# A change to a kernel

A Trainium2 kernel in raw Bass. Each change is traced through the code before it is run; then its result is given, and at the end why.

## The inputs

The reference program's inputs, by name, type and shape:

~~~text
x: float32 [16, 128, 160, 160]
L0_conv_proj_w: float32 [64, 128]
L0_conv_dw1_w3: float32 [64, 1, 3, 3]
L0_conv_dw1_b3: float32 [64]
L0_conv_dw1_w5: float32 [64, 1, 5, 5]
L0_conv_dw1_b5: float32 [64]
L0_conv_dw2_w7: float32 [64, 1, 7, 7]
L0_conv_dw2_b7: float32 [64]
L0_conv_dw2_w9: float32 [64, 1, 9, 9]
L0_conv_dw2_b9: float32 [64]
L0_conv_dw2_w11: float32 [64, 1, 11, 11]
L0_conv_dw2_b11: float32 [64]
L0_conv_att1_w: float32 [2, 64]
L0_conv_att1_b: float32 [2]
L0_conv_att2_w: float32 [3, 64]
L0_conv_att2_b: float32 [3]
L0_conv_sp_w: float32 [2, 2, 7, 7]
L0_conv_sp_b: float32 [2]
~~~

## The kernel

This version passes the check below. Parts that the changes do not touch are left out, as marked.

~~~python
from contextlib import ExitStack
import concourse.bass as bass
from concourse import mybir
ALU = mybir.AluOpType
ACT = mybir.ActivationFunctionType
AX = mybir.AxisListType
F32 = mybir.dt.float32
I32 = mybir.dt.int32
H = W = 160
PIX = H * W
C, C2 = 128, 64
K1 = (3, 5)
K2 = (7, 9, 11)
Q1 = 4
RIN1, ROUT1 = 32, 28
NB1 = 6
# ... lines 17 to 21 left out
G = 4
NG = C2 // G
WH = W // 2
FW = 16
# ... lines 26 to 32 stand in the diff
NPHS = (5, 4)
SL = 270
SLO = 243
TY, TJ = 23, 20
WS2 = 360
SHIFTS = ((0, 0), (-1, 0), (1, 0), (0, 1), (-1, 1), (1, 1))
NT = 27
NU2 = 5
ROWS2 = 18
NU1 = 16
PX1 = 80
# ... lines 44 to 53 stand in the diff
AFTER_LAST.update({g: () for g in range(12, 16)})
def conv_block(nc, x, proj_w, w1, b1, w2, b2, att1_w, att1_b, att2_w, att2_b, sp_w, sp_b, out):
    B = x.shape[0]
    ctx = ExitStack()
    with ctx:
        def sb(name, shape, dt=F32):
            return ctx.enter_context(nc.sbuf_tensor(name, shape, dt))
        def sem(name):
            return ctx.enter_context(nc.semaphore(name))
# ... lines 63 to 71 left out
        nat_d = dram("nat_d", (B, H, W, C2))
        strip_d = dram("strip_d", (3, BK, 54, 30 * C2))
        map1_d = dram("map1_d", (B, 2, 168, W))
        map2_d = dram("map2_d", (B, 2, 168, W))
        gate_d = dram("gate_d", (B, 168, W))
        X = sb("X", [128, NB1, TO1, C2])
# ... lines 78 to 98 stand in the diff
        Lc = L[:, :].rearrange("p (n c) -> p n c", c=C2)
        ident = sb("ident", [128, 128])
        wsp = sb("wsp", [128, 7, 128])
        minc = sb("minc", [128, 4, W + 6])
        M1 = MM[:, 0:492].rearrange("p (m z) -> p m z", m=2)
        M2 = MM[:, 492:978].rearrange("p (m z) -> p m z", m=2)
        M2a = MM[:, 978:1464].rearrange("p (m z) -> p m z", m=2)
# ... lines 106 to 109 left out
        projt = sb("projt", [C, C2])
# ... lines 111 to 134 left out
        psB = [ctx.enter_context(nc.psum_tensor(f"psB{i}", [128, 512], F32)) for i in range(2)]
        psC = [ctx.enter_context(nc.psum_tensor(f"psC{i}", [128, 512], F32)) for i in range(4)]
# ... lines 137 to 148 left out
        s_ones = sem("s_ones")
        pad2_done = sem("pad2_done")
# ... lines 151 to 157 stand in the diff
        xc_ready = sem("xc_ready")
        turn_mm = sem("turn_mm")
# ... lines 160 to 172 left out
        conv1_mm = sem("conv1_mm")
        conv1_evac = sem("conv1_evac")
        red1_steps = sem("red1_steps")
        nat1_ready = sem("nat1_ready")
        map1_stored = sem("map1_stored")
        att1_stored = sem("att1_stored")
# ... lines 179 to 181 left out
        w2_doubled = sem("w2_doubled")
        bin_ready = sem("bin_ready")
# ... lines 184 to 189 stand in the diff
        map2_stored = sem("map2_stored")
        min_loaded = sem("min_loaded")
# ... lines 192 to 196 left out
        g1_loaded = sem("g1_loaded")
# ... lines 198 to 203 left out
        f2_add = sem("f2_add")
        xf_loaded = [sem(f"xf_loaded{i}") for i in range(2)]
        out2_stored = [sem(f"out2_stored{i}") for i in range(2)]
# ... lines 207 to 217 stand in the diff
            if isinstance(value, int) and value <= 0:
                return
            eng.wait_ge(s, value)
        def wait_alone(eng, s, value):
            if isinstance(value, int) and value <= 0:
                return
            eng.wait_ge(s, value)
            eng.sem_inc(waits_met)
        def repeat(eng, lo, hi, body, written=0):
            for i in range(lo, min(lo + written, hi)):
                body(i)
            if lo + written < hi:
                with eng.Fori(lo + written, hi) as i:
                    body(i)
        class Turn:
            def __init__(self, s):
# ... lines 234 to 238 left out
                if fixed and s == B + 1:
                    self.n = B - 1
                self.also = fixed and s == B
                self.after = AFTER_LAST if fixed and s == B + 1 else AFTER
# ... lines 243 to 248 stand in the diff
            with eng.Fori(4, B - 1) as s:
                body(Turn(s))
            for s in range(B - 1, B + 2):
                body(Turn(s))
        def neg_step(ap, count):
            return bass.AP(ap.tensor, ap.offset, [list(ap.ap[0]), [-1, count]])
# ... lines 255 to 267 stand in the diff
            return ((0, 48), (48, 6 if r == 0 else 5))
# ... lines 269 to 274 stand in the diff
                    kk = w.shape[2] * w.shape[3]
                    src = w.rearrange("c a h w -> c (a h w)")
                    sp.dma_start(wnat[:, o:o + kk], src).then_inc(s_wnat, 16)
                    if n < 2:
                        sp.dma_start(wn1[:, o:o + kk], src).then_inc(s_wnat, 16)
                    o += kk
                sp.dma_start(spw[:, :], bass.AP(sp_w.tensor, sp_w.offset, [[196, 1], [1, 196]])).then_inc(s_wnat, 16)
                sp.dma_start(projt[:, :], proj_w.rearrange("o c -> c o")).then_inc(s_wnat, 16)
                sp.dma_start(a1t[:, :], att1_w.rearrange("o c -> c o")).then_inc(s_wnat, 16)
                sp.dma_start(a2t[:, :], att2_w.rearrange("o c -> c o")).then_inc(s_wnat, 16)
                for v in range(2):
                    sp.dma_start(b1n[:, v:v + 1], bass.AP(b1[v].tensor, 0, [[1, C2], [1, 1]])).then_inc(s_wnat, 16)
                for v in range(3):
                    sp.dma_start(b2n[:, v:v + 1], bass.AP(b2[v].tensor, 0, [[1, C2], [1, 1]])).then_inc(s_wnat, 16)
                sp.dma_start(attb[:, 0:2], bass.AP(att1_b.tensor, 0, [[2, 1], [1, 2]])).then_inc(s_wnat, 16)
                sp.dma_start(attb[:, 2:5], bass.AP(att2_b.tensor, 0, [[3, 1], [1, 3]])).then_inc(s_wnat, 16)
# ... lines 291 to 349 left out
            def load_gate(m):
# ... lines 351 to 354 left out
                for cg in range(2):
                    for k in range(3):
                        n = 10 if (cg, k) == (1, 2) else 30
                        src = bass.AP(gate_d.tensor, m * (168 * W) + 90 * cg + 30 * k, [[18 * W, BR], [W, 18], [1, n]])
                        dst = Gt[k:NT:3, 540 * cg:540 * cg + 540].rearrange("p (r j) -> p r j", j=30)[:, :, 0:n]
                        sp.dma_start(dst, src).then_inc(g2_loaded, 16)
            def land(s, bc):
                for p, po, r, lo, hi in ((0, 0, 0, 0, 192), (1, 0, 0, 192, 320), (1, 128, 1, 0, 64), (2, 0, 1, 64, 256)):
                    src = bass.AP(strip_d.tensor, (p * BK + bc) * 54 * 1920 + po, [[192, PB], [6 * 1920, BR], [1, hi - lo]])
                    sp.dma_start(Lc[64 * r:64 * r + PB].rearrange("p (n f) c -> p n (f c)", f=5)[:, BR * bc:BR * bc + BR, lo:hi],
                                 src).then_inc(landed, 16)
            def store_att1(s):
                wait_alone(sp, conv1_evac, 32 * (s + 1))
                for b in range(NB1):
                    n = min(ROUT1, H - ROUT1 * b)
                    for k in range(Q1):
# ... lines 371 to 381 stand in the diff
                        f0 = s * (PIX * C2) + (p + 3 * p0) * W * C2
                        for do, fo, strips, run in ((54 * 1920, 15 * C2, 4, 1920), (15 * C2, 0, 1, 960), (5 * 54 * 1920, 135 * C2, 1, 1600)):
                            mid = [[54 * 1920, strips]] if strips > 1 else []
                            mid2 = [[1920, strips]] if strips > 1 else []
                            sp.dma_start(bass.AP(strip_d.tensor, d0 + do, [[1920, n]] + mid + [[1, run]]),
                                         bass.AP(nat_d.tensor, f0 + fo, [[3 * W * C2, n]] + mid2 + [[1, run]])).then_inc(strip_stored, 16)
            def load_g1(m):
                wait_alone(sp, pr_ready, 16 * m)
                sp.dma_start(G1[:, :, :, :].rearrange("p u r j -> p (u r) j"),
                             bass.AP(gate_d.tensor, m * (168 * W), [[10, PX1], [800, 32], [1, 10]])).then_inc(g1_loaded, 16)
            def turn(t):
                s, m = t.s, t.m
                if t.two:
# ... lines 395 to 404 left out
                    for u in range(NU2):
# ... lines 406 to 408 left out
                        if u < 3:
                            wait_alone(sp, out2_stored[u % 2], xf_count(m, u))
# ... lines 411 to 418 left out
                if t.new:
                    store_att1(s)
# ... lines 421 to 432 stand in the diff
            nc.gpsimd.memset(RA[0:C2, 0:4664], 0.0).then_inc(s_memset, 1)
            nc.gpsimd.memset(minc[:, :, :], 0.0)
            nc.gpsimd.memset(RE[:, 0:2 * W], 0.0).then_inc(x_zeroed, 1)
# ... lines 436 to 443 left out
            nc.gpsimd.affine_select(mask[:, 16:18], mask[:, 16:18], [[0, 2]], ALU.is_ge, 0.0, base=23,
                                    channel_multiplier=-1).then_inc(s_memset, 1)
# ... lines 446 to 476 stand in the diff
            def zero(dst, parts, times, n):
                pool.dma_start(dst, view(minc[0:parts, :, :], 0, [[0, times], [1, n]])).then_inc(s_zeroed, 16)
# ... lines 479 to 497 left out
            def store_map1(s):
                wait_alone(pool, nat1_ready, s + 1)
                for m in range(2):
                    v = nat1[64 + 32 * m:64 + 32 * m + 28, :].rearrange("p (b w) -> p b w", w=W)
                    d = map1_d[s, m, 3:3 + 140, :].rearrange("(b i) w -> i b w", i=ROUT1)
# ... lines 503 to 547 stand in the diff
                if isinstance(s, int) and s == 0:
# ... lines 549 to 555 stand in the diff
                if t.conv2:
# ... lines 557 to 569 left out
                elif t.conv2:
# ... lines 571 to 573 left out
                    repeat(pool, 1, 8, pairs)
                if t.conv2:
                    wait_alone(pool, w2_doubled, 32 * (k + 1))
                if t.new:
# ... lines 578 to 584 stand in the diff
        def _(act):
# ... lines 586 to 594 left out
            def drain(s, f, n):
                act.wait_ge(proj_mm, n + 1)
                wait(act, turn_mm, n - XCR + 1)
                nc.scalar.activation(xc[f % XCR], psA[f % 2][:, :], ACT.Identity).then_inc(xc_ready, 1)
            def evac_proj(s, f, n):
                b, k = divmod(f, NF)
                act.wait_ge(turn_mm, n + 1)
                dst = X[:, b, 0:T1, :].rearrange("p (v t) c -> p t v c", v=2)[:, 4 * k:4 * k + 4, :, :]
                nc.scalar.activation(dst, psB[f % 2][:, :].rearrange("p (t v c) -> p t v c", t=4, v=2),
                                     ACT.Identity).then_inc(proj_evac, 1)
            def project(s):
                n0 = NFS * s
                if isinstance(s, int) and s == 0:
                    act.wait_ge(pads_stored, 16 * 5)
                drain(s, 0, n0)
# ... lines 610 to 615 stand in the diff
            def load_w1(pair, v1):
# ... lines 617 to 656 left out
            def turn(t):
# ... lines 658 to 701 left out
                if t.conv2:
                    wait_alone(act, landed, LND * (k + 1))
                    bring(0, 0)
                    def groups(h, more=True):
# ... lines 706 to 718 left out
        def _(pe):
            pe.wait_ge(s_wnat, 16 * 21)
            def project(s, b, k):
                n = (s * NB1 + b) * NF + k
                if k == 0:
                    wait_x(pe, s, b)
                    if b == 0 or b == NB1 - 1:
                        pe.wait_ge(x_zeroed, 2 * s + (1 if b == 0 else 2))
                wait(pe, xc_ready, n - 1)
# ... lines 728 to 734 stand in the diff
                n = s * NFS + f
# ... lines 736 to 740 left out
            def turn_map2(m):
                wait_alone(pe, red2_steps, 2 * (m + 1))
# ... lines 743 to 750 left out
            def project_all(t):
                s = t.s
                if isinstance(s, int) and s == 0:
                    pe.wait_ge(ident_ready, 1)
                wait_alone(pe, conv1_evac, 32 * s)
# ... lines 756 to 762 stand in the diff
                    if f == MAPS_AFTER and t.two:
# ... lines 764 to 806 left out
            def finish2(m, u):
                wait_alone(pe, att2_gated, NU2 * m + u + 1)
                for t9 in range(9):
                    t = 9 * u + t9
                    p, k = divmod(t9, 3)
                    if t >= 2:
                        wait_alone(pe, f2_add, 45 * m + t - 1)
                    for f in range(3):
                        q = 9 * p + 3 * f + k
                        slot = 2 * NT * u + 2 * q
# ... lines 817 to 829 stand in the diff
                wait_alone(pe, bin_ready, 16 * k + g + 1)
                src = binf[q].rearrange("p (c f k b) -> p c f k b", c=G, f=5, k=BK)
                for p in range(2):
                    wait_alone(pe, w2_doubled, 32 * k + 4 * h + 2 * q + p + 1)
                    wait_alone(pe, conv2_evac, k * 32 + 2 * g + p - 1)
                    for ch in range(2):
                        for n, (dr, dc) in enumerate(SHIFTS):
                            a, b = max(0, -dr), min(BR, BR - dr)
                            z = 180 * dc + 60 * (1 - dr)
                            for r in range(2):
                                nf = NPHS[r]
                                for cg in range(2):
                                    kk = 3 - (dc if cg == 1 else 0)
                                    o = psC[2 * p + r][64 * cg:64 * cg + PB, ch * nf * 27:(ch + 1) * nf * 27].rearrange(
                                        "p (f k b) -> p f k b", f=nf, k=3)
                                    rows = slice(64 * r, 64 * r + PB + 1)
                                    ins = nc.tensor.matmul(o[:, :, 0:kk, a:b], w2t[2 * q + p][rows, ch, z:z + PB],
                                                           src[rows, 2 * p + ch, 0:nf, 3 * cg + dc:3 * cg + dc + kk, a + dr:b + dr],
                                                           start=(n == 0), stop=(n == 5), skip_group_check=True)
                    ins.then_inc(conv2_mm, 1)
            def turn(t):
                s, m, n, k = t.s, t.m, t.n, t.k
                if t.new:
                    project_all(t)
                    route(t)
                    pe.wait_ge(idx_ready, s + 1)
# ... lines 856 to 862 stand in the diff
                        for hf in range(2):
                            spatial(m, hf)
                pieces, halves = 0, 0
                for g in range(NG):
# ... lines 867 to 869 left out
                    for what, u in t.after[g]:
                        if what == "f1" and t.one:
                            if t.two:
                                wait_alone(pe, f2_add, 45 * m + 9 * halves)
                                if halves == 0 and pieces > 0:
# ... lines 875 to 885 stand in the diff
                                finish2(m, u)
                                halves += 1
                if t.conv2:
# ... lines 889 to 891 left out
                    def groups(h):
                        for q in range(2):
                            conv2(k, 2 * h + q, q, h)
                    if t.also:
# ... lines 896 to 902 stand in the diff
        @block.vector
        def _(dve):
# ... lines 905 to 910 left out
            for v, k in enumerate(K1):
                e = (5 - k) // 2
                for kh in range(k):
                    src = wnat[:, o + kh * k + k - 1:o + kh * k + k]
# ... lines 915 to 926 left out
            for v, k in enumerate(K2):
                e = (11 - k) // 2
                for a in range(k):
                    src = wnat[:, o + a * k + k - 1:o + a * k + k]
# ... lines 931 to 934 left out
            for v in range(3):
                src = view(pad2[:, v, :, :].rearrange("p y z -> p (y z)"), 19, [[-1, TJ], [29, TY], [1, CC]])
# ... lines 937 to 946 stand in the diff
                    nc.vector.tensor_reduce(stats[:, r0:r0 + 2, 0], xs[:, i0:i0 + 2, :], AX.X, ALU.add)
                    nc.vector.tensor_copy(stats[:, r0:r0 + 2, 1:3], xs[:, i0:i0 + 2, 0:2])
                    nc.vector.tensor_copy(stats[:, r0:r0 + 2, 3:5], xs[:, i0:i0 + 2, W - 2:W])
                nc.vector.tensor_reduce(part[:, b, 2:4], xs[:, own, 0:2].rearrange("p i w -> p w i"), AX.X, ALU.add)
                nc.vector.tensor_reduce(part[:, b, 4:6], xs[:, own, W - 2:W].rearrange("p i w -> p w i"), AX.X, ALU.add)
                nc.vector.tensor_reduce(part[:, b, 0:1], xs[:, own, :], AX.XY, ALU.add).then_inc(x_summed, 1)
            def stats_total(s):
                dve.wait_ge(x_summed, NB1 * (s + 1))
                nc.vector.tensor_reduce(stats[:, 0, 1:5], part[:, :, 2:6].rearrange("p b k -> p k b"), AX.X, ALU.add)
                nc.vector.tensor_reduce(stats[:, 0, 0:1], part[:, :, 0], AX.X, ALU.add).then_inc(stats_ready, 1)
# ... lines 957 to 1010 left out
            def reduce1(s):
                dve.wait_ge(conv1_evac, 32 * (s + 1))
                src = X[:, :, :, :].rearrange("p b t c -> p (b t) c")
                nc.vector.tensor_reduce(M1[:, 0, :], src, AX.X, ALU.add)
                nc.vector.tensor_reduce(M1[:, 1, :], src, AX.X, ALU.max).then_inc(red1_steps, 1)
            def spread1(s):
                dve.wait_ge(red1_steps, s + 1)
                wait_alone(dve, map1_stored, 64 * s)
                for m in range(2):
                    a = M1[:, m, :].rearrange("p (b t) -> p b t", t=TO1)
                    d = nat1[64 + 32 * m:64 + 32 * m + ROUT1, :].rearrange("p (b t k) -> p b t k", b=NB1, k=Q1)
                    for k in range(Q1):
# ... lines 1023 to 1041 stand in the diff
                    dve.wait_ge(map2_mm, 6 * m + e + 1)
                    if e == 0:
                        wait_alone(dve, map2_stored, MP2 * m)
                    for cg in range(2):
                        src = view(psC[e % 4][0:NT, :], 64 * cg, [[124, 3], [CC, RR], [1, CC]])
# ... lines 1047 to 1050 left out
            def combine(m):
# ... lines 1052 to 1054 left out
                nc.vector.tensor_tensor(minc[0:48, :, px], m1[0:48, :, :], minc[0:48, :, px], ALU.add).then_inc(min_steps, 1)
                dve.wait_ge(min_steps, 3 * m + 2)
                nc.vector.tensor_scalar(minc[0:48, :, px], minc[0:48, :, px], 1.0 / C, None, ALU.mult).then_inc(min_steps, 1)
# ... lines 1058 to 1068 left out
            def take_gate(m):
                dve.wait_ge(g2_mm, m + 1)
                for cg in range(2):
                    rows = slice(64 * cg, 64 * cg + PB)
                    for par in range(2):
                        dst = G2s[rows, :].rearrange("p (u f k t) -> p f u k t", u=NU2, k=3, t=2)[:, :, 0:NU2 - par, :, par]
                        src = psB[0][rows, 0:9 * NT].rearrange("p (f b k) -> p f b k", f=9, k=3)[:, :, par:BR:2, :]
# ... lines 1076 to 1083 left out
            def finish2(m, u):
                q = u % 2
                rows = slice(0, 128 if u < 4 else 64)
                dve.wait_ge(xf_loaded[q], xf_count(m, u))
                for t9 in range(9):
# ... lines 1089 to 1092 left out
                    def add(g0, ng, c0, n, f):
# ... lines 1094 to 1100 left out
                    else:
                        add(0, 1, 0, CC, 3)
                        add(1, 1, 0, 3, 3)
                        ins = add(1, 1, 3, 1, 1)
# ... lines 1105 to 1122 stand in the diff
                if t.two:
                    spread2(m)
                if t.new:
# ... lines 1126 to 1133 left out
                    route_indices(s)
                if t.two:
# ... lines 1136 to 1142 stand in the diff
                        if what == "f1" and t.one:
                            finish1(n, u)
                            if u < NU1 - 2:
                                gate1(n, u + 2)
                        if what != "f1" and t.two:
                            if what == "gt":
# ... lines 1149 to 1151 left out
                                if not t.new and not t.conv2:
                                    wait_alone(dve, g1_loaded, 16 * (n + 1))
# ... lines 1154 to 1165 left out
                if t.also:
                    wait_alone(dve, g1_loaded, 16 * (n + 2))
                    for u in range(2):
                        gate1(n + 1, u)
                    for u in range(NU1):
# ... lines 1171 to 1181 stand in the diff
                    spread1(s)
            for b in range(2):
# ... lines 1184 to 1207 left out
~~~

## The check

Each version is built for the chip and then run in the instruction-level simulator with its race detector on. The run must end, and the outputs must be finite and agree with the reference within bounds. A version can fail by a data race, a semaphore race, a deadlock, NaN or inf, wrong values, a read of memory that it has not written, or a refusal by the build. The simulator fills memory that was never written with NaN and refuses most reads of bytes that still belong to an earlier tile. The race detector takes semaphore waits and drains, with what follows from them, as order. Queue order serves between TensorE's matmuls and transposes, except in the row-tile case below; on another engine it does not order a compute instruction's write after an earlier compute instruction's read, whatever the distance. It also counts as data races, when nothing orders them, two engines on one PSUM bank and 32-partition quadrant, reads included; two matmuls from different row tiles of one tiling mode into one bank and quadrant; and two Pool instructions in which different Q7 cores both read or both write the same 16 partitions, the cores being counted from each operand's start partition. A wait on an engine's compute instruction covers its earlier compute instructions. Most reads of SBUF or PSUM bytes last written under another tensor's name are refused, padding included.

## Change 1, to the kernel above

~~~diff
--- before.py
+++ after.py
@@ -26,7 +26,7 @@
 NF = WH // FW
 NFS = NB1 * NF
 XCR = 3
-MAPS_AFTER = 5
+MAPS_AFTER = 8
 RR, CC = 6, 10
 PB = RR * CC
 BR, BK = 9, 6
@@ -44,10 +44,10 @@
 SPB = 40
 W1B = 5
 MEAN_STEPS, ROUTE_STEPS = 17, 30
-AFTER = {0: (("f1", 0),), 1: (("gt", 0), ("f1", 1)), 2: (("f2", 0), ("f1", 2)), 3: (("f2", 1), ("f1", 3)),
-         4: (("f2", 2), ("f1", 4)), 5: (("f2", 3), ("f1", 5)), 6: (("f2", 4), ("f1", 6)),
-         7: (("f1", 7),), 8: (("f1", 8),), 9: (("f1", 9),), 10: (("f1", 10),),
-         11: (("f1", 11),), 12: (("f1", 12), ("f1", 13)), 13: (("f1", 14),), 14: (("f1", 15),), 15: ()}
+EARLY = 6
+AFTER = {0: (("f1", 6),), 1: (("gt", 0), ("f1", 7)), 2: (("f2", 0),), 3: (("f2", 1), ("f1", 8)),
+         4: (("f2", 2),), 5: (("f2", 3), ("f1", 9)), 6: (("f2", 4),), 7: (("f1", 10),), 8: (("f1", 11),),
+         9: (("f1", 12),), 10: (("f1", 13),), 11: (("f1", 14),), 12: (("f1", 15),), 13: (), 14: (), 15: ()}
 AFTER_LAST = {0: (("gt", 0), ("f1", 0), ("f2", 0)), 1: (("f1", 1), ("f1", 2), ("f2", 1)), 2: (("f1", 3), ("f1", 4), ("f2", 2)),
               3: (("f1", 5), ("f1", 6), ("f2", 3)), 4: (("f1", 7), ("f1", 8), ("f2", 4))}
 AFTER_LAST.update({g: (("f1", g + 4),) for g in range(5, 12)})
@@ -78,21 +78,24 @@
         L = sb("L", [128, SL * C2])
         RX = sb("RX", [128, 15680])
         RA, RE, RO, RS = RX[:, 0:5120], RX[:, 5120:10240], RX[:, 10240:15360], RX[:, 15360:15680]
-        xsb = [t.rearrange("p (i w) -> p i w", w=W) for t in (RE, RO)]
+        Xf = X[:, :, :, :].rearrange("p b t c -> p (b t c)")
+        xbuf = [t.rearrange("p (i w) -> p i w", w=W) for t in (RE, RO, Xf[:, 10496:15616])]
+        XBUF, XNTH, XPER = (0, 1, 2, 0, 1, 0), (1, 1, 1, 2, 2, 3), (3, 2, 1)
+        xsb = [xbuf[q] for q in XBUF]
         w2t = [RA[:, 720 * j:720 * j + 720].rearrange("p (c z) -> p c z", c=2) for j in range(4)]
         binf = [RA[:, 2880 + 1080 * q:2880 + 1080 * q + 1080] for q in range(2)]
         xc = [RA[:, 512 * q:512 * q + 512] for q in range(XCR)]
         Mt = RA[0:NT, 1536:3696].rearrange("p (m z) -> p m z", m=2)
         nat1 = RA[:, 1536:2496]
         m1 = RA[:, 3696:4336].rearrange("p (b w) -> p b w", b=4)
-        Xf = X[:, :, :, :].rearrange("p b t c -> p (b t c)")
-        at = [[t[0:PX1, 1280 * q:1280 * q + 1280].rearrange("p (r j c) -> p r j c", r=2, j=10) for q in range(2)] for t in (RA, Xf)]
-        pr = [[t[0:PX1, 2560 + 1280 * q:2560 + 1280 * q + 1280] for q in range(2)] for t in (RA, Xf)]
+        XE = Xf[:, 2624:10144]
+        at = [[t[0:PX1, 1280 * q:1280 * q + 1280].rearrange("p (r j c) -> p r j c", r=2, j=10) for q in range(2)] for t in (RA, XE)]
+        pr = [[t[0:PX1, 2560 + 1280 * q:2560 + 1280 * q + 1280] for q in range(2)] for t in (RA, XE)]
         xf = [RE[:, 0:ROWS2 * W], RO[:, 0:ROWS2 * W]]
         MM = sb("MM", [128, 1464])
         w1t = [t.rearrange("p (c z) -> p c z", c=2) for t in [RE[:, 2880 + 704 * j:2880 + 704 * j + 704] for j in range(3)]
                + [MM[:, 704 * j:704 * j + 704] for j in range(2)]]
-        xa = [[t[:, 800 * q:800 * q + 800] for q in range(3)] for t in (RX[:, 13120:15520], Xf[:, 5120:7520])]
+        xa = [[t[:, 800 * q:800 * q + 800] for q in range(3)] for t in (RX[:, 13120:15520], XE[:, 5120:7520])]
         sg = RO[64:64 + SPB, 0:1280].rearrange("p (o n) -> p o n", o=2)
         Gt = RO[0:NT, 0:1080]
         Gp = RO[0:NT, 1080:2232].rearrange("p (f z) -> p f z", f=9)
@@ -151,7 +154,7 @@
         psum_set = sem("psum_set")
         ident_zero = sem("ident_zero")
         ident_ready = sem("ident_ready")
-        x_loaded = [sem(f"x_loaded{i}") for i in range(2)]
+        x_loaded = [sem(f"x_loaded{i}") for i in range(3)]
         x_zeroed = sem("x_zeroed")
         x_summed = sem("x_summed")
         proj_mm = sem("proj_mm")
@@ -184,6 +187,7 @@
         conv2_mm = sem("conv2_mm")
         conv2_evac = sem("conv2_evac")
         red2_parts = sem("red2_parts")
+        red2_joined = sem("red2_joined")
         red2_steps = sem("red2_steps")
         map2_mm = sem("map2_mm")
         map2_evac = sem("map2_evac")
@@ -207,11 +211,13 @@
         at_loaded = [sem(f"at_loaded{i}") for i in range(2)]
         xa_loaded = [sem(f"xa_loaded{i}") for i in range(3)]
         pr_ready = sem("pr_ready")
+        early_at = [sem(f"early_at{i}") for i in range(2)]
+        early_xa = [sem(f"early_xa{i}") for i in range(3)]
+        early_stored = [sem(f"early_stored{i}") for i in range(3)]
         f1_mm = sem("f1_mm")
         f1_add = sem("f1_add")
         out1_stored = [sem(f"out1_stored{i}") for i in range(3)]
         X2 = (32 + 32 + 16, 32 + 32)
-        XA = (6, 5, 5)
         NZ = 12
         ST1, SST, LND, MP2 = 16 * 24, 16 * 18, 16 * 24, 16 * 12
         def wait(eng, s, value):
@@ -243,6 +249,7 @@
                 self.conv2 = not fixed or 1 <= s <= B
                 self.next = not fixed or s + 1 < B
                 self.first = 1 if fixed and s <= 1 else 0
+                self.early = self.two and self.new
         def samples(eng, body):
             for s in range(4):
                 body(Turn(s))
@@ -255,13 +262,32 @@
         def view(ap, offset, dims):
             return bass.AP(ap.tensor, ap.offset + offset, [list(ap.ap[0])] + [list(d) for d in dims])
         def wait_x(eng, s, b):
-            eng.wait_ge(x_loaded[b % 2], 16 * (3 * s + b // 2 + 1))
+            eng.wait_ge(x_loaded[XBUF[b]], 16 * (XPER[XBUF[b]] * s + XNTH[b]))
         def w1_count(s, pair):
             return 16 * ((7 if pair % W1B < 2 else 6) * s + pair // W1B + 1)
-        def late(n):
-            return 1 if isinstance(n, int) and n >= B - 3 else 0
-        def xa_count(n, u):
-            return 32 * (XA[u % 3] * n + u // 3 + 1)
+        def begin_of(n):
+            return 0 if isinstance(n, int) and n >= B - 2 else EARLY
+        def place(n, u):
+            return 1 if u < EARLY or (isinstance(n, int) and n >= B - 3) else 0
+        def among(lo, hi, ring, q):
+            return sum(1 for u in range(lo, hi) if u % ring == q)
+        def before(n, ring, q):
+            full = 1 if isinstance(n, int) and n == B - 1 else 0
+            return among(EARLY, NU1, ring, q) * (n - full) + full * among(0, NU1, ring, q)
+        def is_early(n, u):
+            return u < begin_of(n)
+        def at_wait(eng, n, u):
+            q = u % 2
+            if is_early(n, u):
+                eng.wait_ge(early_at[q], 16 * (among(0, EARLY, 2, q) * n + u // 2 + 1))
+            else:
+                eng.wait_ge(at_loaded[q], 16 * (before(n, 2, q) + among(begin_of(n), u + 1, 2, q)))
+        def xa_wait(eng, n, u):
+            q = u % 3
+            if is_early(n, u):
+                eng.wait_ge(early_xa[q], 32 * (among(0, EARLY, 3, q) * n + u // 3 + 1))
+            else:
+                eng.wait_ge(xa_loaded[q], 32 * (before(n, 3, q) + among(begin_of(n), u + 1, 3, q)))
         def xf_count(m, u):
             return X2[u % 2] * m + (32 * (u // 2 + 1) if u < 4 else 80)
         def row_groups(r):
@@ -269,6 +295,7 @@
         block = ctx.enter_context(nc.Block())
         @block.sync
         def _(sp):
+            sp.dma_start(xbuf[2][:, :, :], x[0, :, 2 * ROUT1 - 2:2 * ROUT1 + 30, :]).then_inc(x_loaded[2], 16)
             with nc.allow_non_contiguous_dma(reason="small weights, once"):
                 o = 0
                 for n, w in enumerate((*w1, *w2)):
@@ -371,11 +398,40 @@
                         t0, j = (1 if k < 2 else 0), (k + 2) % 4
                         dst = bass.AP(nat_d.tensor, s * (PIX * C2) + (ROUT1 * b * W + j) * C2, [[W * C2, n], [Q1 * C2, T1], [1, C2]])
                         sp.dma_start(dst, X[32 * k:32 * k + n, b, t0:t0 + T1, :]).then_inc(att1_stored, 16)
+            def load_x2(s):
+                sp.dma_start(xsb[2][:, :, :], x[s, :, 2 * ROUT1 - 2:2 * ROUT1 + 30, :]).then_inc(x_loaded[2], 16)
+            def early_load_at(m, u):
+                sp.dma_start(at[1][u % 2].rearrange("p r j c -> p r (j c)"),
+                             bass.AP(nat_d.tensor, m * (PIX * C2) + u * (10 * W * C2), [[10 * C2, PX1], [5 * W * C2, 2], [1, 640]])
+                             ).then_inc(early_at[u % 2], 16)
+            def early_load_xa(m, u):
+                for k in range(2):
+                    src = bass.AP(x.tensor, m * (C * PIX) + u * (10 * W) + 5 * W * k, [[PIX, C2], [1, 800]])
+                    sp.dma_start(xa[1][u % 3][64 * k:64 * k + 64, :], src).then_inc(early_xa[u % 3], 16)
+            def early_store(m, u):
+                wait_alone(sp, f1_add, 32 * m + 2 * u + 2)
+                for k in range(2):
+                    dst = bass.AP(out.tensor, m * (C * PIX) + u * (10 * W) + 5 * W * k, [[PIX, C2], [1, 800]])
+                    sp.dma_start(dst, xa[1][u % 3][64 * k:64 * k + 64, :]).then_inc(early_stored[u % 3], 16)
+            def begin_early(m):
+                for u in range(2):
+                    early_load_at(m, u)
+                for u in range(3):
+                    early_load_xa(m, u)
+            def early_pieces(m):
+                for u in range(EARLY):
+                    if u + 2 < EARLY:
+                        wait_alone(sp, pr_ready, 16 * m + u + 1)
+                        early_load_at(m, u + 2)
+                    early_store(m, u)
+                    if u >= 1 and u + 2 < EARLY:
+                        q = (u + 2) % 3
+                        wait_alone(sp, early_stored[q], 32 * (among(0, EARLY, 3, q) * m + (u - 1) // 3 + 1))
+                        early_load_xa(m, u + 2)
             def make_strips(s):
                 wait_alone(sp, landed, LND * s)
                 if isinstance(s, int) and s == 0:
                     sp.wait_ge(s_zeroed, 16 * NZ)
-                wait_alone(sp, att1_stored, ST1 * (s + 1))
                 for p in range(3):
                     for p0, n in row_groups(p):
                         d0 = p * BK * 54 * 1920 + p0 * 1920
@@ -421,12 +477,22 @@
                 if t.two and (t.new or t.conv2):
                     load_g1(m)
                 if t.new:
+                    wait_alone(sp, att1_stored, ST1 * (s + 1))
+                    wait_alone(sp, red1_steps, s + 1)
+                    if t.early:
+                        begin_early(m)
+                    if t.next:
+                        load_x2(s + 1)
                     make_strips(s)
+                    if t.early:
+                        early_pieces(m)
             samples(sp, turn)
             for q in range(2):
                 sp.wait_ge(out2_stored[q], X2[q] * B)
             sp.wait_ge(s_tables, 16 * 36)
             sp.wait_ge(g1_loaded, 16 * B)
+            for q in range(3):
+                sp.wait_ge(early_stored[q], 32 * among(0, EARLY, 3, q) * (B - 2))
         @block.gpsimd
         def _(pool):
             nc.gpsimd.memset(L[0:C2, 13800:17280], 0.0)
@@ -446,31 +512,27 @@
             pool.wait_ge(s_memset, 3)
             pool.wait_ge(ident_ready, 1)
             pool.wait_ge(x_zeroed, 1)
-            def load_x(s, b):
-                jb = s * NB1 + b
+            def free_x(s, b):
                 if b == 0:
                     wait_alone(pool, conv1_mm, 32 * s)
                     wait_alone(pool, out2_stored[0], X2[0] * (s - 2))
                 elif b == 1:
                     wait_alone(pool, out2_stored[1], X2[1] * (s - 2))
                     for q in range(3):
-                        wait_alone(pool, out1_stored[q], 32 * XA[q] * (s - 3))
+                        wait_alone(pool, out1_stored[q], 32 * before(s - 3, 3, q))
                 else:
-                    wait_alone(pool, x_summed, jb - 1)
-                    wait_alone(pool, proj_mm, NF * (jb - 1))
+                    done = {3: 1, 4: 2, 5: 4}[b]
+                    wait_alone(pool, x_summed, NB1 * s + done)
+                    wait_alone(pool, proj_mm, NF * (NB1 * s + done))
+            def load_x(s, b):
+                free_x(s, b)
                 lo, hi = max(0, ROUT1 * b - 2), min(H, ROUT1 * b + 30)
                 i0 = lo - (ROUT1 * b - 2)
-                pool.dma_start(xsb[b % 2][:, i0:i0 + hi - lo, :], x[s, :, lo:hi, :]).then_inc(x_loaded[b % 2], 16)
+                pool.dma_start(xsb[b][:, i0:i0 + hi - lo, :], x[s, :, lo:hi, :]).then_inc(x_loaded[XBUF[b]], 16)
             def zero_rows(s, b):
-                jb = s * NB1 + b
-                if b == 0:
-                    wait_alone(pool, conv1_mm, 32 * s)
-                    wait_alone(pool, out2_stored[0], X2[0] * (s - 2))
-                else:
-                    wait_alone(pool, x_summed, jb - 1)
-                    wait_alone(pool, proj_mm, NF * (jb - 1))
+                free_x(s, b)
                 rows = slice(0, 2) if b == 0 else slice(H - (ROUT1 * b - 2), RIN1)
-                nc.gpsimd.memset(xsb[b % 2][:, rows, :], 0.0).then_inc(x_zeroed, 1)
+                nc.gpsimd.memset(xsb[b][:, rows, :], 0.0).then_inc(x_zeroed, 1)
                 wait_alone(pool, x_zeroed, 2 * s + (1 if b == 0 else 2))
             load_x(0, 0)
             load_x(0, 1)
@@ -503,45 +565,48 @@
                     pool.dma_start(d, v[:, 0:5, :]).then_inc(map1_stored, 16)
                     pool.dma_start(map1_d[s, m, 143:163, :], v[0:20, 5, :]).then_inc(map1_stored, 16)
             def load_at(n, u):
-                pool.dma_start(at[late(n)][u % 2].rearrange("p r j c -> p r (j c)"),
+                pool.dma_start(at[place(n, u)][u % 2].rearrange("p r j c -> p r (j c)"),
                                bass.AP(nat_d.tensor, n * (PIX * C2) + u * (10 * W * C2), [[10 * C2, PX1], [5 * W * C2, 2], [1, 640]])
                                ).then_inc(at_loaded[u % 2], 16)
             def load_xa(n, u):
                 for k in range(2):
                     src = bass.AP(x.tensor, n * (C * PIX) + u * (10 * W) + 5 * W * k, [[PIX, C2], [1, 800]])
-                    pool.dma_start(xa[late(n)][u % 3][64 * k:64 * k + 64, :], src).then_inc(xa_loaded[u % 3], 16)
+                    pool.dma_start(xa[place(n, u)][u % 3][64 * k:64 * k + 64, :], src).then_inc(xa_loaded[u % 3], 16)
             def store_xa(n, u):
                 wait_alone(pool, f1_add, 32 * n + 2 * u + 2)
                 for k in range(2):
                     dst = bass.AP(out.tensor, n * (C * PIX) + u * (10 * W) + 5 * W * k, [[PIX, C2], [1, 800]])
-                    pool.dma_start(dst, xa[late(n)][u % 3][64 * k:64 * k + 64, :]).then_inc(out1_stored[u % 3], 16)
+                    pool.dma_start(dst, xa[place(n, u)][u % 3][64 * k:64 * k + 64, :]).then_inc(out1_stored[u % 3], 16)
             def begin1(t, n):
-                s, m = t.s, t.m
-                wait_alone(pool, f1_mm, 32 * n)
-                if late(n):
+                s, m, u0 = t.s, t.m, begin_of(n)
+                wait_alone(pool, f1_mm, 32 * n + 2 * u0)
+                if place(n, u0):
                     pool.wait_ge(att1_stored, ST1 * B)
                     pool.wait_ge(red1_steps, B)
+                    for q in range(3):
+                        pool.wait_ge(early_stored[q], 32 * among(0, EARLY, 3, q) * (B - 2))
                 else:
                     wait_alone(pool, map1_stored, 64 * s)
                     wait_alone(pool, turn_mm, NFS * (s + 1))
                     wait_alone(pool, x_summed, NB1 * (s + 1))
                     wait_alone(pool, min_steps, 3 * (m + 1))
-                for u in range(2):
+                for u in range(u0, u0 + 2):
                     load_at(n, u)
-                for u in range(2):
-                    wait_alone(pool, out1_stored[u], 32 * XA[u] * n)
+                for u in range(u0, u0 + 2):
+                    wait_alone(pool, out1_stored[u % 3], 32 * before(n, 3, u % 3))
                     load_xa(n, u)
             def piece1(n, u):
                 if u < NU1 - 2:
                     wait_alone(pool, pr_ready, 16 * n + u + 1)
                     load_at(n, u + 2)
-                    wait_alone(pool, out1_stored[(u + 2) % 3], xa_count(n, u + 2) - 32)
+                    q = (u + 2) % 3
+                    wait_alone(pool, out1_stored[q], 32 * (before(n, 3, q) + among(begin_of(n), u + 2, 3, q)))
                     load_xa(n, u + 2)
                 store_xa(n, u)
             def turn(t):
                 s, n, k = t.s, t.n, t.k
                 if t.new:
-                    for b in range(2, NB1):
+                    for b in range(3, NB1):
                         if b == NB1 - 1:
                             zero_rows(s, b)
                         load_x(s, b)
@@ -549,7 +614,7 @@
                     set_ones()
                 if t.one:
                     begin1(t, n)
-                    for u in range(NU1):
+                    for u in range(begin_of(n), NU1):
                         piece1(n, u)
                 if t.also:
                     begin1(t, n + 1)
@@ -578,7 +643,7 @@
                     store_map1(s)
             samples(pool, turn)
             for q in range(3):
-                pool.wait_ge(out1_stored[q], 32 * XA[q] * B)
+                pool.wait_ge(out1_stored[q], 32 * (before(B - 1, 3, q) + among(0, NU1, 3, q)))
             pool.wait_ge(map1_stored, 64 * B)
             pool.wait_ge(s_zeroed, 16 * NZ)
         @block.scalar
@@ -610,6 +675,11 @@
                 wait_alone(act, red1_steps, s)
                 wait_alone(act, att1_stored, ST1 * s)
                 for f in range(1, NFS):
+                    if f == NF + 1:
+                        for q in range(3):
+                            wait_alone(act, early_stored[q], 32 * among(0, EARLY, 3, q) * (s - 2))
+                    if f == 4 * NF + 1:
+                        wait_alone(act, x_summed, NB1 * s + 3)
                     drain(s, f, n0 + f)
                     evac_proj(s, f - 1, n0 + f - 1)
                 evac_proj(s, NFS - 1, n0 + NFS - 1)
@@ -728,7 +798,7 @@
                 for v in range(2):
                     w0 = v * WH + FW * k
                     o = psA[(b + k) % 2][64 * v:64 * v + 64, :].rearrange("p (w i) -> p i w", i=RIN1)
-                    ins = nc.tensor.matmul(o, projt[:, :], xsb[b % 2][:, :, w0:w0 + FW], start=True, stop=True)
+                    ins = nc.tensor.matmul(o, projt[:, :], xsb[b][:, :, w0:w0 + FW], start=True, stop=True)
                 ins.then_inc(proj_mm, 1)
             def turn_x(s, b, k):
                 f = b * NF + k
@@ -756,7 +826,7 @@
                 fills = [(b, k) for b in range(NB1) for k in range(NF)]
                 project(s, *fills[0])
                 wait_alone(pe, f2_add, 45 * t.m)
-                wait_alone(pe, f1_add, 32 * t.n)
+                wait_alone(pe, f1_add, 32 * t.n + 2 * begin_of(t.n))
                 for f, ((b, k), (bn, kn)) in enumerate(zip(fills[:-1], fills[1:])):
                     project(s, bn, kn)
                     turn_x(s, b, k)
@@ -817,13 +887,13 @@
                         ins = nc.tensor.transpose(psB[t % 2][:, 124 * f:124 * f + 124], L[0:124, slot * C2:slot * C2 + 128],
                                                   ident[0:124, 0:124])
                     ins.then_inc(f2_mm, 1)
-            def finish1(n, u):
+            def finish1(n, u, p):
                 pe.wait_ge(pr_ready, 16 * n + u + 1)
                 for hb in range(2):
                     wait(pe, f1_add, 2 * (16 * n + u) + hb - 1)
                     for jj in range(5):
                         j = 5 * hb + jj
-                        ins = nc.tensor.transpose(psB[hb][:, PX1 * jj:PX1 * jj + PX1], pr[late(n)][u % 2][:, 128 * j:128 * j + 128],
+                        ins = nc.tensor.transpose(psB[hb][:, PX1 * jj:PX1 * jj + PX1], p[:, 128 * j:128 * j + 128],
                                                   ident[0:PX1, 0:PX1])
                     ins.then_inc(f1_mm, 1)
             def conv2(k, g, q, h):
@@ -856,7 +926,7 @@
                     wait_alone(pe, proj_evac, NFS * (s + 1))
                 else:
                     wait_alone(pe, f2_add, 45 * m)
-                    wait_alone(pe, f1_add, 32 * n)
+                    wait_alone(pe, f1_add, 32 * n + 2 * begin_of(n))
                     if t.two:
                         wait_alone(pe, sig_done, 2 * m)
                         turn_map2(m)
@@ -875,11 +945,11 @@
                                     wait_alone(pe, g2_ready, m + 1)
                                 if pieces == 0:
                                     wait_alone(pe, sig_done, 2 * (m + 1))
-                            finish1(n, u)
+                            finish1(n, u, pr[place(n, u)][u % 2])
                             pieces += 1
                         if what != "f1" and t.two:
                             if t.one and pieces > 0:
-                                wait_alone(pe, f1_add, 32 * n + 2 * pieces)
+                                wait_alone(pe, f1_add, 32 * n + 2 * begin_of(n) + 2 * pieces)
                             if what == "gt":
                                 turn_gate(m)
                             else:
@@ -896,7 +966,17 @@
                         wait_alone(pe, f2_add, 45 * (m + 1))
                         for g in range(NG):
                             conv2(k, g, g % 2, g // 2)
-                            finish1(n + 1, g)
+                            finish1(n + 1, g, pr[1][g % 2])
+                    elif t.early:
+                        def groups_and_pieces(h):
+                            for q in range(2):
+                                conv2(k, 2 * h + q, q, h)
+                                finish1(m, 2 * h + q - 11, pr[1][1 - q])
+                        repeat(pe, 0, 6, groups)
+                        wait_alone(pe, f2_add, 45 * (m + 1))
+                        finish1(m, 0, pr[1][0])
+                        repeat(pe, 6, 8, groups_and_pieces)
+                        finish1(m, 5, pr[1][1])
                     else:
                         repeat(pe, 0, 8, groups, t.first)
             samples(pe, turn)
@@ -937,10 +1017,9 @@
                 ins = nc.vector.tensor_copy(tab2[:, v, :, :, :], src)
             ins.then_inc(s_pad, 1)
             def take_x(s, b):
-                q = b % 2
                 wait_x(dve, s, b)
                 own = slice(2, 2 + (ROUT1 if b < NB1 - 1 else H - ROUT1 * (NB1 - 1)))
-                xs = xsb[q]
+                xs = xsb[b]
                 if b == 0 or b == NB1 - 1:
                     dve.wait_ge(x_zeroed, 2 * s + (1 if b == 0 else 2))
                     r0, i0 = (1, 2) if b == 0 else (3, 20)
@@ -1023,19 +1102,27 @@
                         t0 = 1 if k < 2 else 0
                         ins = nc.vector.tensor_copy(d[:, :, :, (k + 2) % 4], a[32 * k:32 * k + ROUT1, :, t0:t0 + T1])
                 ins.then_inc(nat1_ready, 1)
-            def reduce2(k, parts=((24, 0, 48, M2a), (32, 48, 64, M2))):
-                for part2, lo, hi, dst in parts:
-                    dve.wait_ge(conv2_evac, 32 * k + part2)
-                    src = Lc[0:124, :, lo:hi].rearrange("p (u f k t) c -> p f u k t c", u=NU2, k=3, t=2)
-                    for mm, op in ((0, ALU.add), (1, ALU.max)):
-                        for par in range(2):
-                            nc.vector.tensor_reduce(dst[0:124, mm, :].rearrange("p (f b k) -> p f b k", f=9, k=3)[:, :, par:BR:2, :],
-                                                    src[:, :, 0:NU2 - par, :, par, :], AX.X, op).then_inc(red2_parts, 1)
-                if parts[-1][0] < 32:
-                    return
-                dve.wait_ge(red2_parts, 8 * (k + 1))
+            def reduce2(k, part2, mm):
+                need, lo, hi, dst = ((16, 0, 32, M2a), (24, 32, 48, M2), (32, 48, 64, M2))[part2]
+                op = (ALU.add, ALU.max)[mm]
+                dve.wait_ge(conv2_evac, 32 * k + need)
+                if part2 == 2:
+                    dve.wait_ge(red2_joined, 2 * k + mm + 1)
+                src = Lc[0:124, :, lo:hi].rearrange("p (u f k t) c -> p f u k t c", u=NU2, k=3, t=2)
+                for par in range(2):
+                    nc.vector.tensor_reduce(dst[0:124, mm, :].rearrange("p (f b k) -> p f b k", f=9, k=3)[:, :, par:BR:2, :],
+                                            src[:, :, 0:NU2 - par, :, par, :], AX.X, op).then_inc(red2_parts, 1)
+            def join2(k, part2):
+                last = part2 == 2
+                dve.wait_ge(red2_parts, 12 * k + 4 * part2 + 4)
+                dst, done = (M2, red2_steps) if last else (M2a, red2_joined)
                 for mm, op in ((0, ALU.add), (1, ALU.max)):
-                    nc.vector.tensor_tensor(M2[0:124, mm, :], M2[0:124, mm, :], M2a[0:124, mm, :], op).then_inc(red2_steps, 1)
+                    nc.vector.tensor_tensor(dst[0:124, mm, :], M2[0:124, mm, :], M2a[0:124, mm, :], op).then_inc(done, 1)
+            def reduce2_rest(k):
+                for part2 in (1, 2):
+                    for mm in range(2):
+                        reduce2(k, part2, mm)
+                    join2(k, part2)
             def spread2(m):
                 for e in range(6):
                     mm, p = divmod(e, 3)
@@ -1105,18 +1192,17 @@
                     ins.then_inc(f2_add, 1)
             def gate1(n, u):
                 q = u % 2
-                dve.wait_ge(at_loaded[q], 16 * (8 * n + u // 2 + 1))
+                at_wait(dve, n, u)
                 wait(dve, f1_mm, 2 * (16 * n + u) - 2)
                 g = G1[:, u:u + 1, :, :].rearrange("p u r j -> p (u j) r").unsqueeze(3).broadcast_to([PX1, 10, 2, C2])
-                nc.vector.tensor_tensor(pr[late(n)][q].rearrange("p (j r c) -> p j r c", j=10, r=2), at[late(n)][q].rearrange("p r j c -> p j r c"), g,
-                                        ALU.mult).then_inc(pr_ready, 1)
+                nc.vector.tensor_tensor(pr[place(n, u)][q].rearrange("p (j r c) -> p j r c", j=10, r=2),
+                                        at[place(n, u)][q].rearrange("p r j c -> p j r c"), g, ALU.mult).then_inc(pr_ready, 1)
             def finish1(n, u):
-                q = u % 2
-                dve.wait_ge(xa_loaded[u % 3], xa_count(n, u))
+                xa_wait(dve, n, u)
                 for hb in range(2):
                     dve.wait_ge(f1_mm, 2 * (16 * n + u) + hb + 1)
                     src = psB[hb][:, 0:5 * PX1].rearrange("p (j r g) -> p r g j", j=5, r=5)
-                    d = xa[late(n)][u % 3].rearrange("p (r g j) -> p r g j", r=5, j=10)[:, :, :, 5 * hb:5 * hb + 5]
+                    d = xa[place(n, u)][u % 3].rearrange("p (r g j) -> p r g j", r=5, j=10)[:, :, :, 5 * hb:5 * hb + 5]
                     nc.vector.tensor_tensor(d, src, d, ALU.add).then_inc(f1_add, 1)
             def turn(t):
                 s, m, n, k = t.s, t.m, t.n, t.k
@@ -1136,7 +1222,7 @@
                     sum_gate(m)
                 if t.one and (t.new or t.conv2):
                     wait_alone(dve, g1_loaded, 16 * (n + 1))
-                    for u in range(2):
+                    for u in range(begin_of(n), begin_of(n) + 2):
                         gate1(n, u)
                 for g in range(NG):
                     for what, u in t.after[g]:
@@ -1171,11 +1257,29 @@
                         finish1(n + 1, u)
                         if u < NU1 - 2:
                             gate1(n + 1, u + 2)
-                        if u == 13:
-                            reduce2(k, ((24, 0, 48, M2a),))
-                    reduce2(k, ((32, 48, 64, M2),))
+                        if u in (9, 11):
+                            reduce2(k, 0, (u - 9) // 2)
+                    reduce2_rest(k)
+                elif t.early:
+                    for mm in range(2):
+                        reduce2(k, 0, mm)
+                    wait_alone(dve, g1_loaded, 16 * (m + 1))
+                    gate1(m, 0)
+                    gate1(m, 1)
+                    for u in range(EARLY):
+                        if u in (2, 3):
+                            reduce2(k, 1, u - 2)
+                        finish1(m, u)
+                        if u + 2 < EARLY:
+                            gate1(m, u + 2)
+                    join2(k, 1)
+                    for mm in range(2):
+                        reduce2(k, 2, mm)
+                    join2(k, 2)
                 elif t.conv2:
-                    reduce2(k)
+                    for mm in range(2):
+                        reduce2(k, 0, mm)
+                    reduce2_rest(k)
                 if t.new:
                     if isinstance(s, int) and s == 0:
                         dve.wait_ge(s_zeroed, 16 * NZ)
~~~

### Trace

1. Hunks in order.
- `MAPS_AFTER` 5 to 8; `EARLY = 6`; `AFTER` starts f1 at piece 6.
- Third x buffer `Xf[:, 10496:15616]`; `XE = Xf[:, 2624:10144]` holds `at[1]`, `pr[1]`, `xa[1]`.
- New semaphores `x_loaded[2]`, `red2_joined`, `early_*`; `t.early`; count helpers.
- SP: first load of `xbuf[2]`, `load_x2`, early loads and stores, `att1_stored` wait moved.
- Pool: `free_x`, blocks 3 to 5, pieces from `begin_of(n)`.
- ACT: two waits in `project`.
- PE: `xsb[b]`, `finish1(n, u, p)`, early branch.
- DVE: `reduce2` in three parts, `join2`, early branch.

2. Turn indices. The lines setting m, n, k are left out. `out2_stored ... (s - 2)`, `before(s - 3, ...)` and `also` at s == B with `n + 1` = B-1 give m = s-1 or s-2 and n = s-2 or s-3. If n = B-2 at s = B, then n = s-2; `conv2` for 1 <= s <= B suggests k = s-1. At `load_x(s, 1)`, issued during turn s-1, n = s-3 has just finished, yet `before(s-3)` counts only samples below s-3. The passing code waited `XA[q] * (s - 3)`, the same sample count, so the translation is faithful. `AFTER_LAST` at s = B+1 holds f1 0 to 15, and `begin_of` is 0 for n >= B-2. With n = B-1 at s = B+1 and `also` doing n+1, these conflict unless `self.n = B - 1` is an override: n = s-3, so at s = B n = B-3, n+1 = B-2, and s = B+1 is forced to B-1. Then m = s-2; early runs for s = 2..B-1, m = 0..B-3, B-2 samples, matching `(B - 2)`.

3. Layout. M1 has 246 columns per map = NB1·TO1, so TO1 = 41; a block is 2624 elements, X is 15744. XE starts at block 1. `at[1]` is Xf 2624:5184, `pr[1]` 5184:7744, `xa[1]` 7744:10144 (blocks 1 to 3, block 3 ending at 10496). `xbuf[2]` is 10496:15616, blocks 4 and 5, in bounds. All are views of X, so the name matches. No new SBUF tensor.

4. `x_loaded` counts: XBUF (0,1,2,0,1,0), XNTH (1,1,1,2,2,3), XPER (3,2,1) agree. `done` {3:1, 4:2, 5:4}: block 3 follows block 0, block 4 follows 1, block 5 follows 3, so 4 blocks done. `zero_rows` for b = 5 uses `xsb[5]` = RE rows 22:32, after `free_x`. Correct.

5. `xbuf[2]` at s = 0. The first SP DMA writes X blocks 4 and 5 with no wait; any initial fill of X would stand in left-out lines. The DMA writes raw x into column t = 40 of block 4 (Xf 13056:13120), which `evac_proj` does not rewrite (`0:T1`, T1 = 40 from 160/Q1). Whether conv1 rewrites or needs that column as zero is in left-out lines.

6. ACT overwriting block 4. `evac_proj(f-1)` with f = 21 is fill 20, b = 4; before it `x_summed >= 6s+3` covers DVE's block 2 reads. PE's block 2 projections precede `turn_mm` in PE order, and a wait covers earlier instructions. Closed.

7. `load_x2(s+1)`: preceded by `att1_stored` and `red1_steps >= s+1`, so `store_att1` and `reduce1` have read X; `conv1_evac` was waited in `store_att1`. The same waits cover `begin_early`. `spread1` reads M1, not X.

8. ACT overwriting blocks 1 to 3 at turn s. Fill 5 is evacuated at f = 6, after `early_stored[q] >= 64·(s-2)`. Early turns before s are 2..s-1, s-2 samples, 2 pieces per q. Each store waited `f1_add`, which follows PE's `pr` reads and DVE's `at` reads. At s <= 2 the value is not positive and is skipped. Block 0 is outside XE.

9. Early SP ring. `early_load_at(u+2)` waits `pr_ready >= 16m+u+1`, gate1(m,u). Sample m-1's pieces 6..15 precede in the same turn (n = m-1), so counts stay monotone. `early_load_xa(u+2)` for u = 1..3: q = 0,1,2, count 32·(2m+1), the store of piece u-1. Pieces 3, 4, 5 load. Per-slot semaphores have one piece in flight.

10. PE early: `finish1(m,0)`, then h = 6,7 give pieces 1,2,3,4 with `pr[1][1-q]` = 1,0,1,0, equal to u%2; then piece 5. The psB wait `f2_add >= 45(m+1)` is present. `finish1(m,0)` waits `f1_add >= 32m-1` for hb 0, covering psB[0]; hb 1 waits 32m.

11. Deadlock? DVE `reduce2(k,0)` needs `conv2_evac` 16 (groups 0 to 7), met in `repeat(0, 6)`. At u = 2, part 1 needs 24 (groups 0 to 11), met before PE's piece 0. Part 2 needs 32: groups 14, 15 come after PE pieces 2, 3, and DVE has finished all six before it waits for part 2. G1: `load_g1(m)` precedes `begin_early` on SP. `make_strips(s)` waits `landed >= LND·s` before `early_pieces`; who lands is left out, but ACT's `bring` waits LND·(k+1) = LND·s before conv2, so it is earlier. SP's `att1_stored` follows conv1 of s; PE's conv1 placement is left out, and if it came after the conv2 groups PE's piece 0 would block. `reduce1` on DVE has `spread1(s)` printed after the early branch, under `if t.new`, and `reduce1` is defined beside it.

12. That placement decides. The DVE turn ends `if t.new: ... s_zeroed ... spread1(s)`; `spread1` waits `red1_steps >= s+1`. If `reduce1(s)` stood in that last block, DVE's `gate1(m,0)` would wait `early_at`, SP would wait `red1_steps >= s+1`, a cycle. The diff context shows two lines after `if t.new`, lines 1179 to 1181, then line 1182 `spread1(s)`, so `reduce1` is not in that block as printed. It is called elsewhere, in left-out lines 1154 to 1165 before `t.also` most plausibly. No cycle is shown.

13. `red2` hazards. 12 parts per k; `join2(k,1)` waits 12k+8, `join2(k,2)` 12k+12. Part 2 overwrites `M2[mm]` after `red2_joined >= 2k+mm+1`. `join2(k,2)` reads M2a written by join 1, covered through `red2_joined` then `red2_parts`. In `also`, u = 9, 11 give mm 0, 1. MM overlap: `w1t[3]`, `w1t[4]` alias MM 0:1408, and M1 is MM 0:492, apart from M2 and M2a. Conv1 finished before `red1_steps`, reading of `w1t` included, if `reduce1` precedes on DVE; the new first write waits only `conv2_evac`, later on PE.

14. Normal ring. With u0 = 6: `at_wait` counts 5 per q per sample; `before(B-1)` = 5(B-2)+8, consistent. xa slots for 6..15: q0 4, q1 3, q2 3. `piece1(6)` loads piece 8 waiting `before + among(6,8,3,2)` = before. `begin1` waits `f1_mm >= 32n+12`. For n = B-3, place is 1 and it waits all early stores. `gate1(n,6)` waits `f1_mm >= 32n+10`, met.

15. Weighing. Counts, slots and rings close on printed lines. The riskiest access is the load into `xbuf[2]` over X blocks 4 and 5, closed by `wait_alone(sp, att1_stored, ST1 * (s + 1))`, `wait_alone(sp, red1_steps, s + 1)` and `x_summed >= NB1 * s + 3`; the first load and column 40 rest on left-out lines. Forecast: it passes.

Verdict before the run: it passes the check (chance of passing: 62 in 100).

### Result

The version passed the check. It also gave the right result on a Trainium2 chip.

## Why change 1 passed

A near version failed with a data race:

~~~text
RaceCondition: Single-core race (core 0)
WRITE(MM) without proper synchronization with prior op READ(MM) which is DVE instruction #207, but this WRITE is only synchronized with DVE instructions through #206.
Prior Instruction I-20607 : DVE TensorTensor wait:S[red2_parts]>=8 out=[dt.float32@MM_set+978:[[1464, 124], [1, 243]]] in=[dt.float32@MM_set+492:[[1464, 124], [1, 243]], dt.float32@MM_set+978:[[1464, 124], [1, 243]]] op=AluOpType.add  update:S[red2_joined]++1
[cut]
~~~

From that version to this one:

~~~diff
--- before.py
+++ after.py
@@ -1107,4 +1107,6 @@
                 op = (ALU.add, ALU.max)[mm]
                 dve.wait_ge(conv2_evac, 32 * k + need)
+                if part2 == 2:
+                    dve.wait_ge(red2_joined, 2 * k + mm + 1)
                 src = Lc[0:124, :, lo:hi].rearrange("p (u f k t) c -> p f u k t c", u=NU2, k=3, t=2)
                 for par in range(2):
@@ -1114,6 +1116,4 @@
                 last = part2 == 2
                 dve.wait_ge(red2_parts, 12 * k + 4 * part2 + 4)
-                if last:
-                    dve.wait_ge(red2_joined, 2 * (k + 1))
                 dst, done = (M2, red2_steps) if last else (M2a, red2_joined)
                 for mm, op in ((0, ALU.add), (1, ALU.max)):
~~~

The change reuses `M2` within one sample. Part 1 reduces into `M2`, `join2(k, 1)` reads `M2` and `M2a` and writes `M2a`, then part 2 reduces into `M2` again. All of this runs on DVE. The deciding rule is the check's: outside TensorE, queue order does not order a compute instruction's write after an earlier compute instruction's read. The line `dve.wait_ge(red2_joined, 2 * k + mm + 1)` in `reduce2` closes it: the join for `mm` completes before `M2[mm]` is overwritten.

The near version had the `red2_joined` wait only in the last `join2`, after the overwrite. I-20607 is `join2(0, 1)` with the add: it waits `red2_parts>=8` (12·0 + 4 + 4), reads offsets 492 (`M2`) and 978 (`M2a`), and increments `red2_joined`. The write is cut from the message; it is likely the first `tensor_reduce` of `reduce2(0, 2, 0)`. That write was synchronized only through #206, one short of the join at #207.

Dropping the wait from `join2` is safe: part 2 with `mm` = 1 waits 2k + 2, and the last join waits `red2_parts` 12k + 12. The kernel before the change reduced into each buffer once per sample and joined last, in place into `M2`.

The Trainium skill, "VectorE: DVE Perf Modes", measures stale same-engine reads after writes, not this order. The near version on a chip: not run.

The trace in hindsight. Step 13 decided it, quoting the `red2_joined` wait, though without stating the rule; step 15 ranked `xbuf[2]` as riskiest instead.

Step 2 is false in "during turn s-1, n = s-3 has just finished": with n = s-3, which that step later adopts, turn s-1 finishes sample s-4, and `before(s - 3, 3, q)` counts samples 0 to s-4, so no gap exists. Its opening "`also` at s == B with `n + 1` = B-1" is false too: with n = s-3, `n + 1` is B-2 there, as the end of the step says.

Steps 2 (turn indices), 5 (first load, column 40), 11 and 12 (placement of conv1, `land`, `reduce1`) and the `w1t` part of 13 rested on left-out lines; step 12 guessed where `reduce1` is called. The pass settles that no cycle and no race was found, and the chip's right result shows column 40 did no harm in that run.

To carry over. When a reduction is split into more parts than it has buffers, so that a DVE instruction overwrites a buffer an earlier DVE join reads, check that the wait on the join's semaphore stands before the overwrite, not before the next join.
